# A change to a kernel

A Trainium2 kernel in raw Bass. Each change is traced through the code before it is run; then its result is given, and at the end why.

## The inputs

The reference program's inputs, by name, type and shape:

~~~text
x: float32 [64, 128, 256]
ctx_1024: float32 [64, 128, 256]
L0_xattn_igate_w: float32 [4, 768]
L0_xattn_igate_b: float32 [4]
L0_xattn_fgate_w: float32 [4, 768]
L0_xattn_fgate_b: float32 [4]
L0_xattn_out_w: float32 [256]
L0_ffn_weight: float32 [256, 256]
L1_xattn_Wq: float32 [256, 256]
L1_xattn_Wkv: float32 [256, 512]
L1_ffn_w_gate: float32 [1024, 256]
L1_ffn_w_up: float32 [1024, 256]
L1_ffn_w_down: float32 [256, 1024]
~~~

## The kernel

This version passes the check below. Parts that the changes do not touch are left out, as marked.

~~~python
from contextlib import ExitStack
import concourse.bass as bass
from concourse import mybir
P = 128
B = 64
E = 256
NH = 4
DH = E // NH
EC = E // P
GB = 4
NG = B // GB
INNER = 1024
IC = INNER // P
AUG = DH + 1
VG = E + 2 * NH + NH
BANKS = 8
LN_EPS = 1e-5
NORM_EPS = 1e-8
Q_EPS = 1e-5
ROUND = 12582912.0
OFFSET = 1536.0
CODE = 8388608.0 + 0x6600
ALU = mybir.AluOpType
ACT = mybir.ActivationFunctionType
AX = mybir.AxisListType
# ... lines 26 to 28 left out
STAGES = ("TB", "TC", "DX", "MB", "QK", "T1", "F0", "W0", "UA", "TX", "UB", "WG", "VG", "T2", "SC",
          "TA", "GA", "WU", "WT", "O", "WD")
NEW = {"TC", "TX", "VG", "GA", "TA"}
MID = {"TB", "DX", "MB", "QK", "UA", "UB"}
OLD = {"T1", "F0", "T2", "SC", "WT", "O"}
WEIGHTS = {"W0", "WG", "WU", "WD"}
USES = {"KQ": 2, "GT": 1, "TB": 1, "TC": 2, "TX": 2, "UA": 2, "UB": 2, "TA": 1, "GA": 1, "MB": 1, "WS": 1, "W0": 1, "WG": 2, "WU": 2,
        "WD": 2}
def uses(stages):
    return [(s, i) for s in stages for i in range(USES.get(s, GB))]
def stages(*groups):
    return [s for s in STAGES if any(s in g for g in groups)]
FIRST = uses(("TC", "TX", "VG", "KQ", "GT", "GA", "WS", "TA"))
SECOND, BODY, NEXT, LAST = (uses(stages(*g)) for g in ((NEW, MID, WEIGHTS), (NEW, MID, OLD), (MID, OLD), (OLD,)))
ROUNDS = len(BODY) // BANKS
assert len(BODY) % BANKS == 0
def half(b):
    return ("UA" if b < GB // 2 else "UB"), b % (GB // 2)
class Banks:
    def __init__(self, order, start, before):
        count = [sum(1 for i in range(start) if i % BANKS == k) for k in range(BANKS)]
        self.at = {}
        self.stages = list(dict.fromkeys(stage for stage, _ in order))
        for i, use in enumerate(order):
            k = (start + i) % BANKS
            count[k] += 1
            self.at[use] = (k, count[k] + before)
    def __call__(self, stage, i=0):
        return self.at[(stage, i)]
def build(nc, x, ctx_in, ig_w, ig_b, fg_w, fg_b, out_w, w0, wq, wkv, w_gate, w_up, w_down, out):
    rows_q = nc.dram_tensor("rows_q", [B, P, E], BF16, kind="Internal").ap()
    with ExitStack() as ctx:
        def sb(name, shape, dt=F32):
            return ctx.enter_context(nc.sbuf_tensor(name, shape, dt))
        def sem(name):
            return ctx.enter_context(nc.semaphore(name))
        banks = ctx.enter_context(nc.psum_tensor("bank", [P, BANKS, 512], F32))
# ... lines 66 to 69 left out
        before = sb("before", [P, P])
# ... lines 71 to 82 left out
        WX = sb("WX", [P, EC, VG])
        WGQ = sb("WGQ", [P, EC, 2 * NH])
        gate_bias = sb("gate_bias", [P, 2 * NH])
        GT = sb("GT", [P, EC, E])
        W0T = sb("W0T", [P, EC, E])
        WGU = sb("WGU", [P, EC, 2, INNER], BF16)
        WD = sb("WD", [P, IC, E], F16)
# ... lines 90 to 123 left out
        D = sb("D", [P, GB, NH, P])
        C = sb("C", [P, GB, NH, P])
# ... lines 126 to 150 left out
        def flat(t):
            names = " ".join("abc"[:len(t.shape) - 1])
            return t[tuple(slice(None) for _ in t.shape)].rearrange(f"p {names} -> p ({names})")
        def rows(t, n, dt=F32):
            return flat(t).bitcast(dt).rearrange("p (r n) -> p r n", n=n) if dt != F32 else \
                flat(t).rearrange("p (r n) -> p r n", n=n)
# ... lines 157 to 170 left out
        c_in = [sem(f"c_in{p}") for p in range(2)]
        x_out = sem("x_out")
        stats = [sem(f"stats{i}") for i in range(4)]
        aggr = [sem(f"aggr{i}") for i in range(4)]
        veps = [sem(f"veps{i}") for i in range(4)]
        rstd = [sem(f"rstd{i}") for i in range(4)]
        qn_ready = sem("qn_ready")
        shift_ready = [sem(f"shift_ready{i}") for i in range(4)]
        mean_rstd = [sem(f"mean_rstd{i}") for i in range(4)]
        nrm_ready = [sem(f"nrm_ready{i}") for i in range(2)]
# ... lines 181 to 206 left out
        FB = 4
        fx = [xg[:, 0, :, :], xg[:, 1, :, :], cg[:, 0, :, :], cg[:, 1, :, :]]
        fn = raw[:, 0:GB, :]
        fr = raw[:, GB:2 * GB, :]
        famax = sb("famax", [P, FB])
        fainv = sb("fainv", [P, FB])
        fscale = sb("fscale", [P, FB])
# ... lines 214 to 231 left out
        f_out = [sem(f"f_out{p}") for p in range(2)]
        f_n = sem("f_n")
        f_am = sem("f_am")
        f_sc = sem("f_sc")
        f_r = sem("f_r")
        f_q = sem("f_q")
        x_turned = [sem(f"x_turned{s}") for s in range(FB)]
        q_out = sem("q_out")
        f_back = sem("f_back")
        f_hm = sem("f_hm")
# ... lines 242 to 254 left out
        def hold(name, eng, semaphore, value):
            eng.wait_ge(semaphore, value)
            eng.sem_inc(held[name], 1)
# ... lines 258 to 261 left out
        def grp(t, g):
            return t[bass.ds(g * GB, GB), :, :].rearrange("b s e -> s b e")
        def schedule(eng, turn):
            turn(Banks(FIRST, 0, 0), 0, None, None, None, None, 0, 0)
            turn(Banks(SECOND, len(FIRST), 0), 1, 0, None, None, None, 1, 1)
            start = len(FIRST) + len(SECOND)
            for z in range(NG - 2):
                y, w = (z - k if z >= k else None for k in (1, 2))
                turn(Banks(BODY, start, z * ROUNDS), z + 2, z + 1, z, y, w, z % 2, (z + 2) % 3)
            turn(Banks(NEXT, start, (NG - 2) * ROUNDS), None, NG - 1, NG - 2, NG - 3, NG - 4, 0, NG % 3)
            turn(Banks(LAST, start + len(NEXT), (NG - 2) * ROUNDS), None, None, NG - 1, NG - 2, NG - 3, 1, (NG + 1) % 3)
        def feed_forward(eng, turn, behind={}):
            def static(g):
                turn(g, g % 4, g == 0, g == NG - 1)
                if g in behind:
                    behind[g]()
            for g in range(3):
                static(g)
            with eng.Fori(0, NG // 4 - 2) as j:
                for p in range(4):
                    turn(4 * j + p + 3, (p + 3) % 4, False, False)
            for g in range(NG - 5, NG):
                static(g)
        @block.sync
        def _(sp):
# ... lines 287 to 300 left out
            def store(g):
                sp.wait_ge(x3_ready, GB * g + GB)
                sp.dma_start(grp(out, g), x3[:, :, :]).then_inc(x_out, 16)
            def load(g, p):
                sp.wait_ge(vaug_ready, GB * (g - 1))
                sp.dma_start(cg[:, p, :, :], grp(ctx_in, g)).then_inc(c_in[p], 16)
            def load_x(g, p):
                sp.wait_ge(x1_ready, g - 1)
                sp.dma_start(xg[:, p, :, :], grp(x, g)).then_inc(x_in[p], 16)
            sp.dma_start(xg[:, 1, :, :], grp(x, 1)).then_inc(x_in[1], 16)
            sp.dma_start(cg[:, 1, :, :], grp(ctx_in, 1)).then_inc(c_in[1], 16)
            load(2, 0)
            load_x(2, 0)
            with sp.Fori(0, NG // 2 - 2) as j:
                for p in range(2):
                    z = 2 * j + p
                    load(z + 3, 1 - p)
                    load_x(z + 3, 1 - p)
                    store(z)
            load(NG - 1, 1)
            load_x(NG - 1, 1)
            store(NG - 4)
            store(NG - 3)
            store(NG - 2)
            sp.wait_ge(x1_ready, NG)
            sp.wait_ge(vaug_ready, GB * NG)
            sp.wait_ge(x_out, 16 * (NG - 1))
            sp.wait_ge(q_out, 16 * (NG - 2) + 16)
            def rows_turned(b, s):
                sp.dma_start_transpose(fqT[:, s, :, :], rows_q[b, :, :] if isinstance(b, int) else
                                       rows_q[bass.ds(b, 1), :, :].rearrange("o s e -> (o s) e")).then_inc(x_turned[s], 16)
            for b in range(FB):
                rows_turned(b, b)
            for g in range(4):
                sp.dma_start(fx[g], grp(out, g)).then_inc(f_in[g], 16)
            store(NG - 1)
            def written():
                sp.wait_ge(q_out, 16 * NG + 16)
                sp.wait_ge(x_out, 16 * NG)
            def turn(g, p, first, last):
                for s in range(FB):
                    i = FB * g + s
                    if not last:
                        hold("sp", sp, u_full, i + 1)
                        rows_turned(i + FB, s)
                    if s == FB - 1 and not first:
                        sp.wait_ge(f_done, FB * g)
                        sp.dma_start(grp(out, g - 1), fo[(p + 1) % 2][:, :, :]).then_inc(f_out[(p + 1) % 2], 16)
                        if not (isinstance(g, int) and g + 3 >= NG):
                            q = (p + 3) % 4
                            sp.dma_start(fx[q], grp(out, g + 3)).then_inc(f_in[q], 16)
            feed_forward(sp, turn, {NG - 5: written})
            sp.wait_ge(f_done, B)
            sp.dma_start(grp(out, NG - 1), fo[1][:, :, :]).then_inc(f_out[1], 16)
            for p in range(2):
                sp.wait_ge(f_out[p], 8 * NG + 16)
        @block.tensor
        def _(pe):
            pe.wait_ge(consts, 1)
            pe.wait_ge(wprep, 1)
            for c in range(EC):
                pe.transpose(ps[6][:, 8 * c:8 * c + 8], grow[:, c * P:(c + 1) * P], ident[0:8, 0:8])
                mm = pe.transpose(ps[6][:, 16 + 8 * c:24 + 8 * c], gsum[:, c * P:(c + 1) * P], ident[0:8, 0:8])
            mm.then_inc(wpe, 1)
            pe.matmul(ps[7][:, 0:8], ones[0:1, :], brow[:, :], start=True, stop=True)
            pe.matmul(ps[7][:, 128:128 + E], ones[0:1, :], orow[:, :], start=True, stop=True).then_inc(wpe, 1)
            def turn(bank, n, m, z, y, w, p, r):
                q = 1 - p
                def open_(stage, i=0):
                    k, value = bank(stage, i)
                    pe.wait_ge(clear[k], value)
                    return ps[k]
                def shut(mm, stage, i=0):
                    mm.then_inc(full[bank(stage, i)[0]], 1)
                def moved(stage, i=0):
                    k, value = bank(stage, i)
                    pe.wait_ge(clear[k], value + 1)
                for stage in bank.stages:
                    if stage == "QK":
                        for pair in range(GB // 2):
                            o = [open_("QK", 2 * pair + odd) for odd in range(2)]
                            for i in range(GB):
                                b, c = 2 * pair + i // 2, i % 2
                                mm = [pe.matmul(o[odd][:, i * P:(i + 1) * P],
                                                qcT[q][odd * DH:(odd + 1) * DH, EC + c, b, :],
                                                qcT[q][odd * DH:(odd + 1) * DH, c, b, :],
                                                start=True, stop=True) for odd in range(2)]
                            for odd in range(2):
                                shut(mm[odd], "QK", 2 * pair + odd)
                    if stage == "WS":
                        o = open_("WS")
                        pe.wait_ge(wprep, 5)
                        shut(pe.matmul(o[:, 0:4], ones[:, :], part_abs[:, :], start=True, stop=True), "WS")
                    if stage in WEIGHTS:
                        k = ("W0", "WG", "WU", "WD").index(stage)
# ... lines 396 to 408 left out
                    if stage == "DX":
                        pe.wait_ge(spl_ready, m + 1)
                        if isinstance(m, int) and m == 0:
                            pe.wait_ge(ready, 1)
                        o = [open_("DX", b) for b in range(GB)]
                        tile = [slice(32 * b, 32 * b + 32) for b in range(GB)]
                        for b in range(GB):
                            pe.matmul(o[b][:, :], spl[q][tile[b], :], pick[tile[b], :, :],
                                      start=True, stop=False, skip_group_check=True)
                        for h in range(NH):
                            mm = [pe.matmul(o[b][:, h * P:(h + 1) * P], unpick[tile[b], h, :], spl[q][tile[b], :],
                                            start=False, stop=True, skip_group_check=True) for b in range(GB)]
                        for b in range(GB):
                            shut(mm[b], "DX", b)
# ... lines 423 to 440 left out
                    if stage in ("TA", "TB"):
                        rows_at, turned = (0, qcT[p]) if stage == "TA" else (1, qcT[q])
                        o = open_(stage)
                        if isinstance(n, int) and n == 0:
                            moved("GT")
                        for c in range(EC):
# ... lines 447 to 468 left out
                    if stage == "VG":
                        if isinstance(n, int) and n == 0:
                            pe.wait_ge(wcopy, 2)
                            pe.wait_ge(wload[6], 16)
                        for b in range(GB):
# ... lines 474 to 476 left out
                            for c in range(EC):
                                pe.matmul(o[:, 0:VG], qcT[p][:, EC + c, b, :], WX[:, c, :],
                                          start=(c == 0), stop=False, skip_group_check=True)
                            for c in range(EC):
                                mm = pe.matmul(o[:, E:E + 2 * NH], qcT[p][:, c, b, :], WGQ[:, c, :],
                                               start=False, stop=(c == EC - 1), skip_group_check=True)
                            shut(mm, "VG", b)
                    if stage == "GA":
# ... lines 485 to 487 left out
                        ig = igr[:, :, :].rearrange("p b r -> p (b r)")
                        pe.matmul(o[:, 0:P], lf, before[:, :], start=True, stop=False)
                        pe.matmul(o[:, 0:P], ig, ident[:, :], start=False, stop=True)
                        shut(pe.matmul(o[:, P:2 * P], lf, upto[:, :], start=True, stop=True), "GA")
                    if stage == "MB":
                        o = open_("MB")
                        pe.wait_ge(m_ready, m + 1)
                        picked = ident[:, :].rearrange("p (b j) -> p b j", j=32)[:, :, NH:2 * NH]
                        shut(pe.matmul(o[:, 0:16], mT[:, :], picked, start=True, stop=True), "MB")
                    if stage in ("UA", "UB"):
                        for b in range(GB):
# ... lines 499 to 506 left out
                            for h in range(NH):
                                mm = pe.matmul(o[:, h * AUG:(h + 1) * AUG], C[:, b, h, :],
                                               vaug[q][:, b, h, :], start=True, stop=True)
                            shut(mm, *half(b))
                    if stage in ("T1", "T2"):
# ... lines 512 to 539 left out
                    if stage == "O":
                        for b in range(GB):
                            o = open_("O", b)
                            moved("WT", b)
                            shut(pe.matmul(o[:, 0:E], ewT[:, b, :], vg[(r + 1) % 3][:, b, 0:E],
                                           start=True, stop=True), "O", b)
            schedule(pe, turn)
            pe.wait_ge(phase1, 2)
            def gate_up(i, s, g):
                pe.wait_ge(x_turned[s], 16 * g + 16)
                for which, (k, clear_k, full_k) in enumerate(((bG, g_clear, g_full), (bU, u_clear, u_full))):
                    pe.wait_ge(clear_k, i + 1)
                    for half in range(2):
                        for c in range(EC):
                            mm = pe.matmul(ps[k + half], fqT[:, s, c, :],
                                           WGU[:, c, which, half * 512:(half + 1) * 512],
                                           start=(c == 0), stop=(c == EC - 1))
                    mm.then_inc(full_k, 1)
            def product_rows(i, s):
                pe.wait_ge(f_hr, i + 1)
                pe.wait_ge(h_clear, i + 1)
                for c in range(IC):
                    mm = pe.transpose(bank_h[s % 2][:, c * P:(c + 1) * P], fhr_low[:, s % 2, c * P:(c + 1) * P], ident_h[:, :])
                mm.then_inc(h_full, 1)
            def down(i, s):
                pe.wait_ge(o_clear, i + 1)
                o = ps[bO + s % 2]
                pe.wait_ge(h_clear, i + 3)
                for c in range(IC):
                    mm = pe.matmul(o[:, 0:E], fhT[:, s % 2, c * P:(c + 1) * P], WD[:, c, :],
                                   start=(c == 0), stop=(c == IC - 1))
                mm.then_inc(o_full, 1)
            def ffn_turn(g, p, first, last):
                for s in range(FB):
                    i = FB * g + s
                    gate_up(i, s, g)
                    if s > 1 or not first:
                        product_rows(i - 2, s + 2)
                    if s > 2 or not first:
                        down(i - 3, s + 1)
            feed_forward(pe, ffn_turn)
            product_rows(B - 2, 2)
            down(B - 3, 1)
            product_rows(B - 1, 3)
            down(B - 2, 2)
            down(B - 1, 3)
        @block.scalar
        def _(act):
            act.preload_act_table_set("natural_log_exp_and_others")
            act.wait_ge(wpe, 1)
            for c in range(EC):
                act.activation(WGQ[:, c, :], ps[6][:, 8 * c:8 * c + 8], ACT.Copy, scale=8.0)
                a = act.activation(WX[:, c, E:E + 8], ps[6][:, 16 + 8 * c:24 + 8 * c], ACT.Copy)
            a.then_inc(wcopy, 1)
            act.wait_ge(wpe, 2)
            act.activation(gate_bias[:, :], ps[7][:, 0:8], ACT.Copy)
            act.activation(head_scale[:, :], ps[7][:, 128:128 + E], ACT.Copy, bias=1.0).then_inc(wcopy, 1)
            def scale_rows(y, batches):
                if 0 in batches:
                    act.wait_ge(f_sc, 3 * y + 3)
                    if not isinstance(y, int) or y > 0:
                        act.wait_ge(f_q, y)
                for b in batches:
                    act.activation(fr[:, b, :], fn[:, b, :], ACT.Identity, scale=fs127[:, b:b + 1],
                                   bias=magic[:, 0:1]).then_inc(f_r, 1)
            def normalise_rows(y):
                act.wait_ge(shift_ready[3], y + 1)
                if not isinstance(y, int) or y > 0:
                    act.wait_ge(f_r, GB * y)
                for b in range(GB):
                    act.activation(fn[:, b, :], x3[:, b, :], ACT.Identity, scale=rs[3][:, b:b + 1],
                                   bias=shift[3][:, b:b + 1]).then_inc(f_n, 1)
            def whole_rows(g):
                act.wait_ge(f_r, GB * g + GB)
                act.wait_ge(q_out, 16 * g + 16)
                act.activation(fq[:, :, :], fr, ACT.Copy, bias=-CODE).then_inc(f_q, 1)
            def store_rows(g):
                act.wait_ge(f_q, g + 1)
                act.dma_start(grp(rows_q, g), fq[:, :, :]).then_inc(q_out, 16)
            def last_rows_normalised():
                whole_rows(NG - 2)
                normalise_rows(NG - 1)
                store_rows(NG - 2)
            def last_rows_stored():
                scale_rows(NG - 1, range(GB))
                whole_rows(NG - 1)
                store_rows(NG - 1)
            def turn(bank, n, m, z, y, w, p, r):
                q = 1 - p
                def filled(stage, i=0):
                    k, value = bank(stage, i)
                    act.wait_ge(full[k], value)
                    return ps[k], clear[k]
                def normalise(i, src, group, done):
                    act.wait_ge(shift_ready[i], group + 1)
                    for b in range(GB):
                        act.activation(nrm[:, b, :], src[:, b, :], ACT.Identity, scale=rs[i][:, b:b + 1],
                                       bias=shift[i][:, b:b + 1]).then_inc(done, 1)
                def turned_copies(stage, dst):
                    for b in range(GB):
                        o, done = filled(stage, b)
                        act.activation(dst[:, b, :], o[:, 0:E], ACT.Copy).then_inc(done, 1)
                def half_copies(stage, first):
                    for i in range(GB // 2):
                        o, done = filled(stage, i)
                        act.activation(qcT[p][:, first:first + EC, 2 * i:2 * i + 2, :],
                                       o[:, :].rearrange("p (c b s) -> p c b s", c=EC, b=2), ACT.Copy).then_inc(done, 1)
                def key_copy(stage, dst):
                    o, done = filled(stage)
                    act.activation(dst, o[:, :], ACT.Copy).then_inc(done, 1)
                def weight_copies(stage):
                    for i in range(USES[stage]):
                        o, done = filled(stage, i)
                        dst = (flat(W0T) if stage == "W0" else WGU[:, i, 0, :] if stage == "WG" else
                               WGU[:, i, 1, :] if stage == "WU" else flat(WD)[:, i * INNER:(i + 1) * INNER])
                        act.activation(dst, o.bitcast(F16)[:, 0:(2 * E if stage == "W0" else INNER)],
                                       ACT.Copy).then_inc(done, 1)
                def products_out(stage):
                    for b in range(GB):
                        if half(b)[0] != stage:
                            continue
                        o, done = filled(*half(b))
                        v = o[:, 0:NH * AUG].rearrange("p (h d) -> p h d", h=NH)
                        act.activation(us[:, b, :, :], v, ACT.Copy)
                        act.activation(usq[:, b, :, :], v[:, :, 0:DH], ACT.Square).then_inc(done, 1)
                def vg_copy(b):
                    o, done = filled("VG", b)
                    act.activation(vg[r][:, b, :], o[:, 0:VG], ACT.Copy).then_inc(done, 1)
                weights = isinstance(m, int) and m == 0
                starting = isinstance(n, int) and n == 0
                if z is not None:
                    normalise(1, x1, z, nrm_ready[0])
# ... lines 672 to 686 left out
                if n is not None:
                    act.wait_ge(shift_ready[0], n + 1)
                    for b in range(GB):
                        act.activation(qn[:, b, :], xg[:, p, b, :], ACT.Identity, scale=rs[0][:, b:b + 1],
                                       bias=shift[0][:, b:b + 1]).then_inc(qn_ready, 1)
                if w is not None:
                    whole_rows(w)
                if m is not None:
                    products_out("UA")
# ... lines 696 to 699 left out
                if w is not None:
                    store_rows(w)
                if weights:
                    weight_copies("WG")
                if y is not None:
                    normalise_rows(y)
                if n is not None:
                    vg_copy(0)
# ... lines 708 to 728 left out
                if y is not None:
                    scale_rows(y, (0, 1))
                if z is not None:
                    for b in range(GB):
# ... lines 733 to 749 left out
                    weight_copies("WD")
                if y is not None:
                    scale_rows(y, (2, 3))
            schedule(act, turn)
            act.sem_inc(phase1, 1)
            act.wait_ge(phase1, 2)
            def silu(i, s, g, p):
                if s == 0:
                    act.wait_ge(f_back, g + 1)
                act.wait_ge(g_full, i + 1)
                act.activation(fsil[:, s % 2, :], gate, ACT.Silu, scale=fback[:, p, s % FB, 0:1]).then_inc(g_clear, 1)
            def product_t(i, s):
                act.wait_ge(h_full, i + 1)
                act.activation(fhT[:, s % 2, :], bank_h[s % 2], ACT.Copy, bias=-OFFSET).then_inc(h_clear, 1)
            def scale_out(i, s):
                act.wait_ge(f_hback, i + 1)
                act.wait_ge(o_full, i + 1)
                if not isinstance(i, int) or i > 1:
                    act.wait_ge(f_done, i - 1)
                act.activation(fy[:, s % 2, :], ps[bO + s % 2][:, 0:E], ACT.Identity,
                               scale=hback[:, s % FB:s % FB + 1]).then_inc(o_clear, 1)
            def ffn_turn(g, p, first, last):
                for s in range(FB):
                    i = FB * g + s
                    silu(i, s, g, p % 2)
                    if s > 1 or not first:
                        product_t(i - 2, s + 2)
                    if s > 2 or not first:
                        scale_out(i - 3, s + 1)
            feed_forward(act, ffn_turn, {0: last_rows_normalised, 2: last_rows_stored})
            product_t(B - 2, 2)
            scale_out(B - 3, 1)
            product_t(B - 1, 3)
            scale_out(B - 2, 2)
            scale_out(B - 1, 3)
        @block.gpsimd
        def _(pool):
            pool.memset(ident[:, :], 0.0)
            pool.memset(ident_h[:, :], 0.0)
            pool.memset(upto[:, :], 1.0)
            pool.memset(before[:, :], 1.0)
            pool.memset(minus_half[:, :], -0.5)
            pool.memset(magic[:, :], CODE)
            pool.memset(zero[:, :], 0.0)
            pool.memset(ones[:, :], 1.0)
            pool.memset(nlf[:, :, :], 0.0)
            pool.memset(igr[:, :, :], 0.0)
            for p in range(2):
                pool.memset(vaug[p][:, :, :, DH:AUG], 1.0)
            for c in range(EC):
                last = pool.memset(WX[:, c, E + 2 * NH:VG], 0.0)
            last.then_inc(sel0, 1)
            pool.wait_ge(sel0, 1)
            for c in range(EC):
                for k in range(2):
                    last = pool.memset(WX[k * DH:(k + 1) * DH, c, E + 2 * NH + 2 * c + k:E + 2 * NH + 2 * c + k + 1],
                                       1.0 / DH)
            last.then_inc(sel0, 1)
            pool.wait_ge(sel0, 2)
# ... lines 809 to 815 left out
            def power(i, group):
                pool.wait_ge(veps[i], group + 1)
                pool.tensor_tensor(rs[i][:, :], ve[i][:, :], minus_half[:, 0:GB], ALU.pow).then_inc(rstd[i], 1)
            def shifts(i, group):
                pool.wait_ge(rstd[i], group + 1)
                pool.tensor_tensor(shift[i][:, :], mv[i][:, :, 0], rs[i][:, :], ALU.mult).then_inc(mean_rstd[i], 1)
                pool.wait_ge(mean_rstd[i], group + 1)
                pool.tensor_tensor(shift[i][:, :], zero[:, 0:GB], shift[i][:, :],
                                   ALU.subtract).then_inc(shift_ready[i], 1)
            def cut(bank, pair):
                for b in (2 * pair, 2 * pair + 1):
                    k, value = bank("DX", b)
                    hold("pool", pool, clear[k], value + 1)
                    pool.affine_select(out=D[:, b, :, :], in_=D[:, b, :, :], compare_op=ALU.is_ge, fill=0.0,
                                       base=0, pattern=[[0, NH], [1, P]], channel_multiplier=-1).then_inc(d_cut, 1)
            def turn(bank, n, m, z, y, w, p, r):
                def scale_heads(b):
                    k, value = bank(*half(b))
                    pool.wait_ge(clear[k], value + 1)
                    pool.tensor_tensor(hh[:, b, :].rearrange("p (h d) -> p h d", h=NH), us[:, b, :, 0:DH],
                                       head_scale[:, :].rearrange("p (h d) -> p h d", h=NH),
                                       ALU.mult).then_inc(h_scaled, 1)
                if m is not None:
                    cut(bank, 0)
                    cut(bank, 1)
                if n is not None:
                    power(0, n)
                    shifts(0, n)
                if y is not None:
                    power(3, y)
                    shifts(3, y)
                if m is not None:
                    scale_heads(0)
                    scale_heads(1)
                if z is not None:
                    power(2, z)
                    shifts(2, z)
                if m is not None:
                    scale_heads(2)
                    scale_heads(3)
                    pool.wait_ge(h_var, m + 1)
                    pool.tensor_tensor(hr[:, :], hv[:, :], minus_half[:, :], ALU.pow).then_inc(h_rstd, 1)
                if n is not None:
                    for b in range(GB):
                        k, value = bank("VG", b)
                        pool.wait_ge(clear[k], value + 1)
                        mean = vg[r][:, b, E + 2 * NH:VG].unsqueeze(2).broadcast_to([P, NH, DH])
                        pool.tensor_tensor(vaug[p][:, b, :, 0:DH], cg[:, p, b, :].rearrange("p (h d) -> p h d", h=NH),
                                           mean, ALU.subtract).then_inc(vaug_ready, 1)
                if m is not None:
                    power(1, m)
                    shifts(1, m)
                if m is None and z is not None:
                    power(3, z)
                    shifts(3, z)
            schedule(pool, turn)
            def scale_back(i, s):
                if not isinstance(i, int) or i > 3:
                    pool.wait_ge(o_clear, i - 1)
                hold("pool", pool, f_hstep, i + 1)
                pool.tensor_scalar(hback[:, s % FB:s % FB + 1], hstep7[:, s % FB:s % FB + 1], mean_abs[:, 3:4], 1.0,
                                   ALU.mult, ALU.mult).then_inc(f_hback, 1)
            def ffn_round(i, s):
                if not isinstance(i, int) or i > 1:
                    pool.wait_ge(h_full, i - 1)
                hold("pool", pool, f_hs, i + 1)
                pool.tensor_scalar(fhr[:, s % 2, :], fh[:, s % 2, :], hscale[:, s % FB:s % FB + 1], CODE,
                                   ALU.mult, ALU.add).then_inc(f_hr, 1)
            def ffn_out(i, s, g, p):
                if s == 0:
                    pool.wait_ge(f_out[p % 2], 8 * (g - p % 2) + 16)
                    pool.wait_ge(f_in[p], 4 * (g - p) + 16)
                pool.wait_ge(o_clear, i + 3)
                pool.tensor_tensor(fo[p % 2][:, s, :], fy[:, s % 2, :], fx[p][:, s, :], ALU.add).then_inc(f_done, 1)
            def ffn_turn(g, p, first, last):
                for s in range(FB):
                    i = FB * g + s
                    scale_back(i, s)
                    ffn_round(i, s)
                    if s > 2:
                        ffn_out(i - 3, s - 3, g, p)
                    elif not first:
                        ffn_out(i - 3, s + 1, g - 1, (p - 1) % 4)
            pool.wait_ge(phase1, 2)
            feed_forward(pool, ffn_turn)
            for s in range(1, FB):
                ffn_out(B - FB + s, s, NG - 1, 3)
        @block.vector
        def _(dve):
            for k in range(BANKS):
                dve.sem_inc(clear[k], 1)
            for freed, spare in ((g_clear, 1), (u_clear, 1), (h_clear, 2), (o_clear, 2)):
                dve.sem_inc(freed, spare)
            dve.sem_inc(q_out, 16)
            for p in range(2):
                dve.sem_inc(f_out[p], 16)
            chain = [0]
            def link(ins):
                chain[0] += 1
                ins.then_inc(hstep, 1)
                dve.wait_ge(hstep, chain[0])
            def statistics(i, src, group):
                for b in range(GB):
                    dve.bn_stats(st[i][:, b, :], src[:, b, :]).then_inc(stats[i], 1)
                hold("dve", dve, stats[i], GB * group + GB)
                for b in range(GB):
                    dve.bn_aggr(mv[i][:, b, :], st[i][:, b, :]).then_inc(aggr[i], 1)
                dve.wait_ge(aggr[i], GB * group + GB)
                dve.tensor_scalar(ve[i][:, :], mv[i][:, :, 1], LN_EPS, 64.0 if i == 0 else 1.0,
                                  ALU.add, ALU.mult).then_inc(veps[i], 1)
            def part_sum(n):
                dve.wait_ge(wload[2 + n], 16)
                dve.tensor_reduce(part_abs[:, n:n + 1], w_raw[n], AX.XY, ALU.add,
                                  apply_absolute_value=True).then_inc(wprep, 1)
            def means(bank):
                k, value = bank("WS")
                dve.wait_ge(full[k], value)
                dve.tensor_scalar(mean_abs[:, 0:1], ps[k][:, 0:1], 1.0 / (E * E), Q_EPS, ALU.mult, ALU.max)
                link(dve.tensor_scalar(mean_abs[:, 1:4], ps[k][:, 1:4], 1.0 / (INNER * E), Q_EPS, ALU.mult, ALU.max))
                link(dve.reciprocal(mean_inv[:, :], mean_abs[:, :]))
                dve.sem_inc(clear[k], 1)
            def ternary(n):
                link(dve.tensor_scalar(w_raw[n], w_raw[n], mean_inv[:, n:n + 1], ROUND, ALU.mult, ALU.add))
                link(dve.tensor_scalar(w_raw[n], w_raw[n], ROUND, 1.0, ALU.subtract, ALU.min))
                dve.tensor_scalar(w_tern[n], w_raw[n], -1.0, None, ALU.max).then_inc(tern, 1)
            def row_steps(y):
                dve.wait_ge(f_n, GB * y + GB)
                dve.tensor_reduce(famax[:, :], fn[:, :, :], AX.X, ALU.max,
                                  apply_absolute_value=True).then_inc(f_am, 1)
                dve.wait_ge(f_am, y + 1)
                dve.tensor_scalar(fscale[:, :], famax[:, :], Q_EPS, None, ALU.max).then_inc(f_sc, 1)
                dve.wait_ge(f_sc, 3 * y + 1)
                dve.reciprocal(fainv[:, :], fscale[:, :]).then_inc(f_sc, 1)
                for k in range(2):
                    dve.tensor_scalar(back[:, bass.ds(y * GB, GB), k], fscale[:, :], mean_abs[:, 1 + k:2 + k],
                                      1.0 / 127.0, ALU.mult, ALU.mult).then_inc(fsc1, 1)
                dve.wait_ge(f_sc, 3 * y + 2)
                dve.tensor_scalar(fs127[:, :], fainv[:, :], 127.0, None, ALU.mult).then_inc(f_sc, 1)
            dve.wait_ge(x_in[0], 16)
            statistics(0, xg[:, 0, :, :], 0)
            dve.wait_ge(wload[0], 80)
            dve.tensor_tensor(gsum[:, :], grow[:, E:2 * E], grow[:, 2 * E:3 * E], ALU.add).then_inc(wprep, 1)
            dve.wait_ge(consts, 1)
            link(dve.tensor_reduce(row_is[:, :], ident[:, :].rearrange("p (b j) -> p j b", j=32), AX.X, ALU.add))
            link(dve.tensor_reduce(row_of[:, :, :].rearrange("p t h -> p (t h)"),
                                   row_is[:, 0:24].rearrange("p (k r) -> p r k", r=2 * NH), AX.X, ALU.add))
            dve.tensor_reduce(below[:, 0:1], row_is[:, 8:24], AX.X, ALU.add, negate=True)
            dve.tensor_reduce(below[:, 1:2], row_is[:, 16:24], AX.X, ALU.add, negate=True)
            link(dve.tensor_reduce(kind[:, :], row_of[:, :, :], AX.X, ALU.add))
            link(dve.tensor_tensor(keep[:, :], kind[:, 1:2], kind[:, 0:1], ALU.subtract))
            dve.tensor_scalar(running[:, :], ones[:, :], keep[:, 0:1], 3.0e38, ALU.mult, ALU.mult)
            dve.tensor_copy(pick[:, :, :], row_of[:, 0, :].unsqueeze(2).broadcast_to([P, NH, P]))
            link(dve.tensor_scalar(unpick[:, :, :], row_of[:, 1, :].unsqueeze(2).broadcast_to([P, NH, P]), -1.0, None,
                                   ALU.mult))
            dve.sem_inc(ready, 1)
            for n in range(3):
                part_sum(n)
            def turn(bank, n, m, z, y, w, p, r):
                q = 1 - p
                def filled(stage, i=0):
                    k, value = bank(stage, i)
                    dve.wait_ge(full[k], value)
                    return ps[k], clear[k]
                def moved(stage, i):
                    k, value = bank(stage, i)
                    dve.wait_ge(clear[k], value + 1)
                def cut_product(pair):
                    dve.wait_ge(d_cut, GB * m + 2 * pair + 2)
                    for odd in range(2):
                        o, done = filled("QK", 2 * pair + odd)
                        view = [t[:, 2 * pair:2 * pair + 2, odd::2, :] for t in (C, D)]
                        dve.tensor_tensor(view[0], o[:, :].rearrange("p (b h s) -> p b h s", b=2, h=2),
                                          view[1], ALU.mult).then_inc(done, 1)
                weights = isinstance(m, int) and m == 0
                rep = [P, GB, 6, NH]
                if n is not None and not (isinstance(n, int) and n == 0):
                    dve.wait_ge(x_in[p], 8 * (n - p) + 16)
                    statistics(0, xg[:, p, :, :], n)
# ... lines 994 to 1009 left out
                if m is not None:
                    for b in range(GB):
                        moved(*half(b))
                        dve.tensor_reduce(hvar[:, 4 * b:4 * b + 4], usq[:, b, :, :], AX.X, ALU.add).then_inc(u_copied, 1)
                    sums = us[:, :, :, DH:AUG].rearrange("p b h o -> p (b h o)")
                    dve.scalar_tensor_tensor(out=hn[:, :], in0=sums, scalar=-1.0, in1=sums,
                                             op0=ALU.mult, op1=ALU.max).then_inc(hchain, 1)
                    dve.wait_ge(hchain, 5 * m + 1)
                    dve.tensor_tensor(he[:, :], hn[:, :], thr[q][:, :], ALU.max).then_inc(hchain, 1)
                    dve.wait_ge(hchain, 5 * m + 2)
                    dve.tensor_scalar(hn[:, :], he[:, :], NORM_EPS, 1e18, ALU.add, ALU.min).then_inc(hchain, 1)
# ... lines 1021 to 1028 left out
                if y is not None:
                    row_steps(y)
                if weights:
                    k, value = bank("WG", 1)
                    dve.wait_ge(full[k], value)
                    ternary(3)
                if n is not None:
# ... lines 1036 to 1041 left out
                    dve.wait_ge(gstep, 4 * n + 2)
                    dve.tensor_tensor(gabs[:, :, :], gates[:, :, NH:], gneg[:, :, :], ALU.max).then_inc(gstep, 1)
                    dve.tensor_copy(igr[:, :, 0:24].rearrange("p b (k h) -> p b k h", h=NH),
                                    gates[:, :, 0:NH].unsqueeze(2).broadcast_to(rep)).then_inc(g_ready, 1)
                    dve.tensor_scalar(gneg[:, :, :], gneg[:, :, :], 0.0, None, ALU.max).then_inc(gstep, 1)
                if isinstance(n, int) and n == 0:
                    part_sum(3)
                if n is not None:
# ... lines 1050 to 1054 left out
                if z is not None:
                    for b in range(GB):
                        k, value = bank("SC", b)
                        dve.wait_ge(full[k], value)
                        dve.tensor_reduce(negmax[:, b:b + 1], ps[k][:, 0:P], AX.X, ALU.max,
                                          negate=True).then_inc(maxed, 1)
                if m is not None:
                    dve.wait_ge(h_rstd, m + 1)
# ... lines 1063 to 1072 left out
                if n is not None:
                    moved("GA", 0)
                    dve.tensor_tensor_scan(out=am_run[:, :], data0=running[:, :], data1=am[:, :], initial=-3.0e38,
                                           op0=ALU.min, op1=ALU.max).then_inc(am_ready, 1)
                    dve.wait_ge(am_ready, n + 1)
                    dve.tensor_copy(hi_b[:, :], am_run[:, :]).then_inc(sstep, 1)
                    dve.wait_ge(sstep, 3 * n + 1)
                    dve.scalar_tensor_tensor(out=r1[:, :], in0=hi_b[:, :], scalar=below[:, 0:1],
                                             in1=am_run[:, :], op0=ALU.mult, op1=ALU.add).then_inc(sstep, 1)
                    dve.wait_ge(sstep, 3 * n + 2)
                    dve.tensor_copy(mid_b[:, :], r1[:, :]).then_inc(sstep, 1)
                    dve.wait_ge(sstep, 3 * n + 3)
                    dve.scalar_tensor_tensor(out=spl[p][:, :], in0=mid_b[:, :], scalar=below[:, 1:2],
                                             in1=r1[:, :], op0=ALU.mult, op1=ALU.add).then_inc(spl_ready, 1)
                    dve.tensor_tensor(mT[:, :], ncs[:, :], am_run[:, :], ALU.subtract).then_inc(m_ready, 1)
                if z is not None:
                    moved("SC", GB - 1)
                    dve.reciprocal(einv[:, :], esum[:, :]).then_inc(inved, 1)
                    dve.wait_ge(inved, z + 1)
                    if not isinstance(z, int) or z > 0:
                        dve.wait_ge(x_out, 16 * z)
                    for b in range(GB):
                        o, done = filled("O", b)
                        dve.scalar_tensor_tensor(out=x3[:, b, :], in0=o[:, 0:E], scalar=einv[:, b:b + 1],
                                                 in1=x2[:, b, :], op0=ALU.mult, op1=ALU.add).then_inc(done, 1)
                    moved("O", GB - 1)
                    dve.sem_inc(x3_ready, GB)
                if m is None and z is not None:
                    statistics(3, x3, z)
                if isinstance(n, int) and n == 0:
                    means(bank)
                    ternary(0)
            schedule(dve, turn)
            dve.sem_inc(phase1, 1)
            def scales(g, p):
                dve.wait_ge(fsc1, 2 * g + 2)
                dve.tensor_copy(fback[:, p, :, :], back[:, bass.ds(g * FB, FB), :]).then_inc(f_back, 1)
            def ffn_mul(i, s, g, p):
                if s == 0:
                    dve.wait_ge(f_back, g + 1)
                dve.wait_ge(u_full, i + 1)
                dve.wait_ge(g_clear, i + 2)
                if not isinstance(i, int) or i > 1:
                    dve.wait_ge(f_hr, i - 1)
                dve.scalar_tensor_tensor(out=fh[:, s % 2, :], in0=up, scalar=fback[:, p, s % FB, 1:2],
                                         in1=fsil[:, s % 2, :], op0=ALU.mult, op1=ALU.mult).then_inc(u_clear, 1)
                dve.wait_ge(u_clear, i + 2)
                dve.tensor_reduce(hmax[:, s % FB:s % FB + 1], fh[:, s % 2, :], AX.X, ALU.max,
                                  apply_absolute_value=True).then_inc(f_hm, 1)
            def row_scale(i, s):
                dve.wait_ge(f_hm, i + 1)
                if not isinstance(i, int) or i > 3:
                    dve.wait_ge(f_hback, i - 3)
                dve.tensor_scalar(hstep7[:, s % FB:s % FB + 1], hmax[:, s % FB:s % FB + 1], Q_EPS, 1.0 / 127.0,
                                  ALU.max, ALU.mult).then_inc(f_hstep, 1)
                dve.wait_ge(f_hstep, i + 1)
                dve.reciprocal(hscale[:, s % FB:s % FB + 1], hstep7[:, s % FB:s % FB + 1]).then_inc(f_hs, 1)
            scales(0, 0)
            def ffn_turn(g, p, first, last):
                for s in range(FB):
                    i = FB * g + s
                    ffn_mul(i, s, g, p % 2)
                    row_scale(i, s)
                    if s == 1 and not last:
                        scales(g + 1, 1 - p % 2)
            feed_forward(dve, ffn_turn, {1: lambda: row_steps(NG - 1)})
_INS = ['x', 'ctx_1024', 'L0_xattn_igate_w', 'L0_xattn_igate_b', 'L0_xattn_fgate_w', 'L0_xattn_fgate_b',
        'L0_xattn_out_w', 'L0_ffn_weight', 'L1_xattn_Wq', 'L1_xattn_Wkv', 'L1_ffn_w_gate', 'L1_ffn_w_up',
        'L1_ffn_w_down']
_OUTS = [((64, 128, 256), 'float32')]
def kernel(**inputs):
    import numpy as _np
    import concourse.bacc as _bacc
    from concourse import mybir as _mybir
    from concourse.bass_utils import run_bass_kernel_spmd as _run
    nc = _bacc.Bacc("TRN2", target_bir_lowering=False, num_devices=1)
    arrays, args = {}, []
    for name in _INS:
        a = _np.ascontiguousarray(inputs[name])
        arrays[f"in_{name}_dram"] = a
        args.append(nc.dram_tensor(f"in_{name}_dram", a.shape, _mybir.dt.from_np(a.dtype), kind="ExternalInput").ap())
    for i, (shape, dtype) in enumerate(_OUTS):
        dt = _mybir.dt.from_np(_np.dtype(dtype))
        args.append(nc.dram_tensor(f"out_{i}_dram", shape, dt, kind="ExternalOutput").ap())
    build(nc, *args)
    r = _run(nc, [arrays], core_ids=[0])
    return r.results[0]["out_0_dram"]
~~~

## The check

Each version is built for the chip and then run in the instruction-level simulator with its race detector on. The run must end, and the outputs must be finite and agree with the reference within bounds. A version can fail by a data race, a semaphore race, a deadlock, NaN or inf, wrong values, a read of memory that it has not written, or a refusal by the build. The simulator fills memory that was never written with NaN and refuses most reads of bytes that still belong to an earlier tile.

## Change 1, to the kernel above

~~~diff
--- before.py
+++ after.py
@@ -335,8 +335,10 @@
                 sp.dma_start(fx[g], grp(out, g)).then_inc(f_in[g], 16)
             store(NG - 1)
             def written():
+                sp.wait_ge(q_out, 16 * (NG - 1) + 16)
+                sp.wait_ge(x_out, 16 * NG)
+            def all_written():
                 sp.wait_ge(q_out, 16 * NG + 16)
-                sp.wait_ge(x_out, 16 * NG)
             def turn(g, p, first, last):
                 for s in range(FB):
                     i = FB * g + s
@@ -349,7 +351,7 @@
                         if not (isinstance(g, int) and g + 3 >= NG):
                             q = (p + 3) % 4
                             sp.dma_start(fx[q], grp(out, g + 3)).then_inc(f_in[q], 16)
-            feed_forward(sp, turn, {NG - 5: written})
+            feed_forward(sp, turn, {NG - 5: written, NG - 3: all_written})
             sp.wait_ge(f_done, B)
             sp.dma_start(grp(out, NG - 1), fo[1][:, :, :]).then_inc(f_out[1], 16)
             for p in range(2):
@@ -602,11 +604,12 @@
                 for b in batches:
                     act.activation(fr[:, b, :], fn[:, b, :], ACT.Identity, scale=fs127[:, b:b + 1],
                                    bias=magic[:, 0:1]).then_inc(f_r, 1)
-            def normalise_rows(y):
-                act.wait_ge(shift_ready[3], y + 1)
-                if not isinstance(y, int) or y > 0:
-                    act.wait_ge(f_r, GB * y)
-                for b in range(GB):
+            def normalise_rows(y, batches=range(GB)):
+                if 0 in batches:
+                    act.wait_ge(shift_ready[3], y + 1)
+                    if not isinstance(y, int) or y > 0:
+                        act.wait_ge(f_r, GB * y)
+                for b in batches:
                     act.activation(fn[:, b, :], x3[:, b, :], ACT.Identity, scale=rs[3][:, b:b + 1],
                                    bias=shift[3][:, b:b + 1]).then_inc(f_n, 1)
             def whole_rows(g):
@@ -616,14 +619,20 @@
             def store_rows(g):
                 act.wait_ge(f_q, g + 1)
                 act.dma_start(grp(rows_q, g), fq[:, :, :]).then_inc(q_out, 16)
-            def last_rows_normalised():
-                whole_rows(NG - 2)
-                normalise_rows(NG - 1)
-                store_rows(NG - 2)
-            def last_rows_stored():
-                scale_rows(NG - 1, range(GB))
-                whole_rows(NG - 1)
-                store_rows(NG - 1)
+            def last_rows(i):
+                if i == 1:
+                    whole_rows(NG - 2)
+                if i == 2:
+                    store_rows(NG - 2)
+                if 2 <= i < 2 + GB:
+                    normalise_rows(NG - 1, (i - 2,))
+                late = i - FB * (NG - 4)
+                if 0 <= late < GB:
+                    scale_rows(NG - 1, (late,))
+                if late == GB:
+                    whole_rows(NG - 1)
+                if late == GB + 1:
+                    store_rows(NG - 1)
             def turn(bank, n, m, z, y, w, p, r):
                 q = 1 - p
                 def filled(stage, i=0):
@@ -776,7 +785,9 @@
                         product_t(i - 2, s + 2)
                     if s > 2 or not first:
                         scale_out(i - 3, s + 1)
-            feed_forward(act, ffn_turn, {0: last_rows_normalised, 2: last_rows_stored})
+                    if isinstance(i, int):
+                        last_rows(i)
+            feed_forward(act, ffn_turn)
             product_t(B - 2, 2)
             scale_out(B - 3, 1)
             product_t(B - 1, 3)
@@ -938,19 +949,26 @@
                 link(dve.tensor_scalar(w_raw[n], w_raw[n], mean_inv[:, n:n + 1], ROUND, ALU.mult, ALU.add))
                 link(dve.tensor_scalar(w_raw[n], w_raw[n], ROUND, 1.0, ALU.subtract, ALU.min))
                 dve.tensor_scalar(w_tern[n], w_raw[n], -1.0, None, ALU.max).then_inc(tern, 1)
-            def row_steps(y):
-                dve.wait_ge(f_n, GB * y + GB)
-                dve.tensor_reduce(famax[:, :], fn[:, :, :], AX.X, ALU.max,
-                                  apply_absolute_value=True).then_inc(f_am, 1)
-                dve.wait_ge(f_am, y + 1)
+            def row_max(y, batches):
+                some = slice(batches[0], batches[-1] + 1)
+                dve.wait_ge(f_n, GB * y + batches[-1] + 1)
+                dve.tensor_reduce(famax[:, some], fn[:, some, :], AX.X, ALU.max,
+                                  apply_absolute_value=True).then_inc(f_am, len(batches))
+            def row_scales(y):
+                dve.wait_ge(f_am, GB * y + GB)
                 dve.tensor_scalar(fscale[:, :], famax[:, :], Q_EPS, None, ALU.max).then_inc(f_sc, 1)
                 dve.wait_ge(f_sc, 3 * y + 1)
                 dve.reciprocal(fainv[:, :], fscale[:, :]).then_inc(f_sc, 1)
+            def row_back(y):
                 for k in range(2):
                     dve.tensor_scalar(back[:, bass.ds(y * GB, GB), k], fscale[:, :], mean_abs[:, 1 + k:2 + k],
                                       1.0 / 127.0, ALU.mult, ALU.mult).then_inc(fsc1, 1)
                 dve.wait_ge(f_sc, 3 * y + 2)
                 dve.tensor_scalar(fs127[:, :], fainv[:, :], 127.0, None, ALU.mult).then_inc(f_sc, 1)
+            def row_steps(y):
+                row_max(y, range(GB))
+                row_scales(y)
+                row_back(y)
             dve.wait_ge(x_in[0], 16)
             statistics(0, xg[:, 0, :, :], 0)
             dve.wait_ge(wload[0], 80)
@@ -1107,6 +1125,13 @@
             def scales(g, p):
                 dve.wait_ge(fsc1, 2 * g + 2)
                 dve.tensor_copy(fback[:, p, :, :], back[:, bass.ds(g * FB, FB), :]).then_inc(f_back, 1)
+            def last_rows(i):
+                if 6 <= i < 6 + GB:
+                    row_max(NG - 1, (i - 6,))
+                if i == 6 + GB:
+                    row_scales(NG - 1)
+                if i == 7 + GB:
+                    row_back(NG - 1)
             def ffn_mul(i, s, g, p):
                 if s == 0:
                     dve.wait_ge(f_back, g + 1)
@@ -1135,7 +1160,9 @@
                     row_scale(i, s)
                     if s == 1 and not last:
                         scales(g + 1, 1 - p % 2)
-            feed_forward(dve, ffn_turn, {1: lambda: row_steps(NG - 1)})
+                    if isinstance(i, int):
+                        last_rows(i)
+            feed_forward(dve, ffn_turn)
 _INS = ['x', 'ctx_1024', 'L0_xattn_igate_w', 'L0_xattn_igate_b', 'L0_xattn_fgate_w', 'L0_xattn_fgate_b',
         'L0_xattn_out_w', 'L0_ffn_weight', 'L1_xattn_Wq', 'L1_xattn_Wkv', 'L1_ffn_w_gate', 'L1_ffn_w_up',
         'L1_ffn_w_down']
~~~

### Trace

1. The diff, hunk by hunk.
   - SP: `written` waits `q_out` at 16*(NG-1)+16 and keeps `x_out`. New `all_written` waits `q_out` at 16*NG+16, run behind turn NG-3.
   - ACT: `normalise_rows` takes `batches`, with its waits only when 0 is among them.
   - ACT: `last_rows(i)` replaces the two block calls. It touches `fn`, `fr`, `fq`, `x3`, `rows_q`, `f_n`, `f_r`, `f_q`, `q_out`.
   - ACT `ffn_turn` calls it for integer `i`; `behind` is dropped.
   - DVE: `row_steps` becomes `row_max`, `row_scales`, `row_back`. `f_am` now counts batches (`famax`, `fscale`, `fs127`, `back`).
   - DVE: `last_rows(i)` at i = 6..11, called from `ffn_turn`; `behind` is dropped.

2. Which `i` are integers? NG=16 and FB=4. `feed_forward` runs g = 0,1,2 statically, g = 3..10 in the Fori (j = 0,1), and g = 11..15 statically. So `isinstance(i, int)` holds for i = 0..11 and 44..63. ACT acts at 1, 2..5, 48..51, 52 and 53 (`FB * (NG - 4)` = 48). DVE acts at 6..9, 10 and 11. Every scheduled piece falls in a static turn; none is lost or repeated.

3. Can SP fetch rows before they are stored? Turn g issues `rows_turned(i + FB, s)`, group g+1. Before the turns SP waited `q_out` 16*14+16 = 240: the initial 16 plus groups 0..13. Group 14 is fetched in turn 13; `written`, behind turn 11, asks for 256, which includes group 14. Group 15 is fetched in turn 14; `all_written`, behind turn 13, asks for 272. Output rows: `fx` group 15 is loaded in turn 12, after `x_out` 256. Every fetch follows its wait.

4. Can the 256 be met by a mixture of two stores' partial increments? The Trainium skill's DMA page warns of that when two DMAs in flight share a semaphore. Group 15's store follows `whole_rows(15)`, which waits `q_out` 16*15+16 = 256 on the same queue. Group 14's store is likewise behind `whole_rows(14)`'s wait for 240. Only one is ever in flight, so each value has one meaning.

5. ACT's early pieces. i=1: `whole_rows(14)` waits `f_r` 60, reached by `scale_rows(14)` in the LAST turn (y = 14), and `q_out` 240 from `store_rows(13)` there. i=2: `store_rows(14)` waits `f_q` 15, then `normalise_rows(15, (0,))` waits `shift_ready[3]` 16 and `f_r` 60. Pool's `power(3, z)`/`shifts(3, z)` with z = 15 precede `phase1`. At i=3..5 the waits are skipped, but the same in-order queue has already passed them. Overwritten `fn` had two readers: `scale_rows(14)`, covered by `f_r` 60, and the reduce of group 14, covered because `scale_rows(14)` waited `f_sc` 45. Both are closed.

6. DVE's pieces. i=6: `row_max(15, (0,))` waits `f_n` 61, reduces `fn[:, 0:1, :]` into `famax[:, 0:1]` and adds 1 to `f_am`. i=9 waits `f_n` 64. i=10: `row_scales` waits `f_am` 64. Full calls add 4 per group, 15*4 = 60, plus four ones = 64; the ordinary call for y=0 waits 4 and adds 4. Then `f_sc` goes to 46 and 47. i=11: `row_back` reads `fscale` after the earlier wait for 46, raises `fsc1` to 32, waits 47 and writes `fs127`, making `f_sc` 48. The old readers of `fs127`, `scale_rows(14)`, ended before the `f_n` increments waited on. `back` for group 15 is read by `scales(15)` at i=57, which waits `fsc1` 32. The counts agree.

7. Is `then_inc(f_am, len(batches))` with 4 on a compute instruction legal? The Trainium skill's top page lists compute semaphores as incrementing by 1. The printed passing code uses 1 on every compute `then_inc`, and puts larger steps on `sem_inc` (`x3_ready`, GB) or on DMA. No printed line shows a compute increment of 4. Whether the builder refuses it or encodes an add is not shown; as arithmetic, step 6 is sound. This stays a residual risk.

8. ACT's late pieces. i=48: `scale_rows(15, (0,))` waits `f_sc` 48, done at DVE's i=11, and `f_q` 15, so `fr` is no longer being read by `whole_rows(14)`. i=49..51 follow on the queue. i=52: `whole_rows(15)` waits `f_r` 64 and `q_out` 256, so `fq` has been read by the store of 14. i=53: `store_rows(15)` waits `f_q` 16. `q_out` then reaches 272.

9. Can the new placement deadlock? DVE at i=6 needs ACT's i=2 tail, which needs `g_full` 3 and `h_full` 1, all from work at lower indices. DVE at i=9 needs ACT's i=5; `scale_out(2)` there needs `f_hback` 3, `o_full` 3 and `f_done` 1, none from DVE beyond i=5. SP at `all_written` needs ACT to pass i=53. That needs PE's `gate_up(53)`, group 13, fetched in turn 12, already issued. It also needs `scale_out(50)`, hence `f_done` 49 by pool's `ffn_out(48)`: `f_in[0]` 4*12+16 = 64 comes from the load in turn 9, and `f_out[0]` 8*12+16 = 112 from the store of group 10 in turn 11. Nothing there waits for group 14 or 15. No cycle.

10. Are `fn`, `fr`, `fq`, `x3` held longer than something aliased allows? The definitions at lines 214 to 231 are left out. `fn` and `fr` are in `raw`; `fx` is in `xg` and `cg`. In the old code `fn`, `fr` and `fq` were live until behind g=2, by which time every two-slot FFN buffer and all four `fx` tiles had been used, so a longer life meets no new writer. `x3` was read after g=0, now through i=5. `fo[0]` was already written during g=0; `fo[1]` is first written by `ffn_out(4)`, which waits `o_clear` 7, from `scale_out(4)` on ACT at i=7. That is after the last `x3` read.

11. Weighing. All values, orders and lifetimes close on printed lines. The riskiest new access is the transposed fetch of group 14 in turn 13, closed by `sp.wait_ge(q_out, 16 * (NG - 1) + 16)` behind turn 11. The remaining doubt is the increment of 4 on a vector instruction, which would be met at the build. A pass is forecast, with refusal by the build as the main alternative.

Verdict before the run: it passes the check (chance of passing: 84 in 100).

### Result

The version passed the check. It also gave the right result on a Trainium2 chip.

## Why change 1 passed

A near version failed with a data race:

~~~text
RaceCondition: Single-core race (core 0)
READ(rows_q) without proper synchronization with prior op WRITE(rows_q) that updates q_out to 256, but this READ only waited on q_out >= 240. Both are SDMA packets (numbered per (queue, engine) ring, over the whole run, in the order their producers registered them): prior is packets on HWDGE queue of Activation (qActDynamicHW) engines 0,1,2,3,4,5,6,7,8,9,10,11,12,13,14,15 (#14 on engine 0); current is packets on HWDGE queue of SP (qSPDynamicHW) engines 0,1,2,3,4,5,6,7,8,9,10,11,12,13,14,15 (#144 on engine 0): different DMA queues, and nothing but a waited semaphore orders packets across queues [cut]
[cut]
~~~

From that version to this one:

~~~diff
--- before.py
+++ after.py
@@ -336,6 +336,8 @@
             store(NG - 1)
             def written():
+                sp.wait_ge(q_out, 16 * (NG - 1) + 16)
+                sp.wait_ge(x_out, 16 * NG)
+            def all_written():
                 sp.wait_ge(q_out, 16 * NG + 16)
-                sp.wait_ge(x_out, 16 * NG)
             def turn(g, p, first, last):
                 for s in range(FB):
@@ -350,5 +352,5 @@
                             q = (p + 3) % 4
                             sp.dma_start(fx[q], grp(out, g + 3)).then_inc(f_in[q], 16)
-            feed_forward(sp, turn, {NG - 3: written})
+            feed_forward(sp, turn, {NG - 5: written, NG - 3: all_written})
             sp.wait_ge(f_done, B)
             sp.dma_start(grp(out, NG - 1), fo[1][:, :, :]).then_inc(f_out[1], 16)
~~~

The place most likely to break is the fetch of group 14 from `rows_q`. Before the turns SP waits `sp.wait_ge(q_out, 16 * (NG - 2) + 16)`, which is 240 and covers groups 0 to 13. Turn g fetches group g+1, so turn 13 reads group 14, whose store raises `q_out` to 256. Here `written` runs behind turn 11 with `sp.wait_ge(q_out, 16 * (NG - 1) + 16)`, which is 256. `all_written` behind turn 13 waits 272 before turn 14 reads group 15.

The near version attached its only `written`, waiting 272, behind turn NG-3 = 13. Turn 13's own fetch had already been issued under 240. That is the message: a READ of `rows_q` that "only waited on q_out >= 240" against a WRITE that updates `q_out` to 256. The first racing packet is likely `rows_turned(56, 0)`.

The rule comes from the message ("nothing but a waited semaphore orders packets across queues") and from the Trainium skill's DMA page: a dependent read waits for the earlier DMA's full count.

Keeping the 272 wait behind turn 11 would likely hang, because `store_rows(15)` now sits at i=53 and needs group 13, fetched in turn 12 (not run).

The trace in hindsight. Step 3 decided it: 240 before the turns, 256 before turn 13, 272 before turn 14. Those counts recompute and match the near message. Step 4's single store in flight also holds: `whole_rows(15)` waits 256 before group 15 is stored. Steps 5, 6 and 8 recount correctly (`f_am` 64, `f_sc` 48, `fsc1` 32, `f_r` 64), as do step 9's 64 and 112.



The result settles step 7's doubt: the build took `then_inc(f_am, len(batches))` with 4, and the chip result was right. Step 10's aliasing rested partly on left-out lines; the pass shows no conflict in this run.

To carry over. When a change delays DRAM stores that another DMA queue reads back, find the turn in which each group is fetched and check that a wait for that group's full semaphore count precedes that turn. A wait attached behind a turn does not protect the fetches inside it.
